# A change to a kernel

A Trainium2 kernel in raw Bass. Each change is traced through the code before it is run; then its result is given, and at the end why.

## The inputs

From the reference program:

~~~python
kernel_name = 'mk_audio_tower_d2_tok_aud1d768_r4_79a2a0'
~~~

The reference program's inputs, by name, type and shape:

~~~text
x: float32 [32, 40000]
L0_tok_mel_filters: float32 [40, 51]
L0_tok_dct: float32 [13, 40]
L0_tok_w_proj: float32 [13, 192]
L0_tok_b_proj: float32 [192]
L0_attn_w_qkv: float32 [576, 192]
L0_attn_b_qkv: float32 [576]
L0_attn_w_proj: float32 [192, 192]
L0_attn_b_proj: float32 [192]
L0_ffn_ln1_g: float32 [192]
L0_ffn_ln1_b: float32 [192]
L0_ffn_qkv_w: float32 [192, 576]
L0_ffn_proj_w: float32 [192, 192]
L0_ffn_proj_b: float32 [192]
L0_ffn_ln2_g: float32 [192]
L0_ffn_ln2_b: float32 [192]
L0_ffn_gate_w: float32 [192, 8]
L0_ffn_gate_b: float32 [8]
L0_ffn_w1: float32 [8, 192, 768]
L0_ffn_b1: float32 [8, 768]
L0_ffn_w2: float32 [8, 768, 192]
L0_ffn_b2: float32 [8, 192]
L1_attn_w_key: float32 [512, 192]
L1_attn_w_value: float32 [512, 192]
L1_attn_w_query: float32 [512, 192]
L1_attn_w_gate: float32 [8, 192]
L1_attn_w_out: float32 [192, 512]
L1_ffn_switch_w: float32 [192, 8]
L1_ffn_switch_b: float32 [8]
L1_ffn_w1: float32 [8, 192, 768]
L1_ffn_b1: float32 [8, 768]
L1_ffn_w2: float32 [8, 768, 192]
L1_ffn_b2: float32 [8, 192]
~~~

## The kernel

This version passes the check below. Parts that the changes do not touch are left out, as marked.

~~~python
# ... lines 1 to 4 stand in the diff
F32 = mybir.dt.float32
BF16 = mybir.dt.bfloat16
I32 = mybir.dt.int32
I16 = mybir.dt.int16
ALU = mybir.AluOpType
ACT = mybir.ActivationFunctionType
AX = mybir.AxisListType
RMAX = bass.bass_isa.ReduceOp.max
B, AUDIO, HOP, FRAME = 32, 40000, 160, 100
S = 1 + (AUDIO - FRAME) // HOP
TR = S // 2
N = B * S
NT = N // TR
BINS = FRAME // 2 + 1
FILTERS, MFCC = 40, 13
D = 192
DH = D // 2
HEADS, HD = 12, 16
GROUPS = HEADS // 4
HPB = 32
PAIRS = HEADS // 2
QK = 2 * GROUPS * 128
QKV = QK + D
# ... lines 28 to 37 left out
BIG = 3.0e38
BITS = 28
MEM_HEADS, MEM = 8, 512
DECAY = 0.95
PARTS_Q, PARTS_K = (0, 0, 0, 1, 1, 2), (0, 1, 2, 0, 1, 0)
STACK = len(PARTS_Q) * HD
# ... lines 44 to 57 left out
    def sb(self, name, shape, dt=F32):
        return self.ctx.enter_context(self.nc.sbuf_tensor(self.prefix + name, shape, dt))
    def ps(self, name, shape, dt=F32):
        return self.ctx.enter_context(self.nc.psum_tensor(self.prefix + name, shape, dt))
    def sem(self, name):
        self.sems.append(self.ctx.enter_context(self.nc.semaphore(self.prefix + name)))
        return self.sems[-1]
class Chain:
    def __init__(self, eng, sem):
        self.eng, self.sem, self.n, self.base = eng, sem, 0, 0
    def start(self, base):
        self.base, self.n = base, 0
    def of(self, ins):
        self.n += 1
        ins.then_inc(self.sem, 1)
        return ins
    def sync(self):
        self.eng.wait_ge(self.sem, self.base + self.n)
    def link(self, ins):
        self.of(ins)
        self.sync()
class Row:
    def __init__(self, b, u, k, first=False):
        self.b, self.u, self.k, self.first = b, u, k, first
def rows(eng, body):
    with eng.Fori(0, B // 2) as i:
        for u in range(2):
            body(Row(i * 2 + u, u, i))
def rows_skewed(eng, first, step, last):
    first(Row(0, 0, 0))
    with eng.Fori(0, B // 2 - 1) as i:
        step(Row(i * 2 + 1, 1, i), Row(i * 2, 0, i))
        step(Row(i * 2 + 2, 0, i + 1), Row(i * 2 + 1, 1, i))
    end = Row(B - 1, 1, B // 2 - 1)
    step(end, Row(B - 2, 0, B // 2 - 1))
    last(end)
def load_store_rows(sp, load, store):
    load(Row(0, 0, 0, first=True))
    load(Row(1, 1, 0, first=True))
# ... lines 97 to 102 left out
def rows_deep(eng, step, depth, n=B):
# ... lines 104 to 122 left out
        self.passed = c.sem(name + "ln_passed")
        self.rstd_ready = c.sem(name + "rstd_ready")
def inverse_root(nc, pool, ln, n):
    pool.wait_ge(ln.ve_ready, n + 1)
    nc.gpsimd.tensor_tensor(ln.rstd[0:TR, :], ln.ve[0:TR, :], ln.half[0:TR, :], ALU.pow).then_inc(ln.rstd_ready, 1)
# ... lines 128 to 136 left out
def norm_apply(nc, dve, src, dst, ln, n):
    dve.wait_ge(ln.rstd_ready, n + 1)
    for t in range(2):
        last = nc.vector.tensor_scalar(dst[0:TR, t, :], src[0:TR, t, :], ln.mv[0:TR, t, 0:1], ln.rstd[0:TR, t:t + 1],
                                       ALU.subtract, ALU.mult)
    return last
# ... lines 143 to 146 left out
def par(keep, name, p=128):
    i = PAR[name]
    return keep["par"][0:p, i:i + 1]
class Scalars:
    def __init__(self, nc, ch, tile, first):
        self.nc, self.ch, self.tile, self.at = nc, ch, tile, first
# ... lines 153 to 180 left out
    both = [s.tt(s.tt(e[:, 0:1], e[:, 1:2], ALU.max), e[:, 2:3], ALU.max) for e in (top, low)]
    s1 = s.scale(*both)
    inv1 = s.inverse(s1, out=col("inv1"))
    zero1 = s.round(s.tt(both[1], inv1, ALU.mult))
    most1 = s.ts(zero1, -1.0, ALU.mult, 255.0, ALU.add)
    s.ts(most1, MAGIC, ALU.add, out=col("top1"))
# ... lines 187 to 190 left out
    s.ts(inv2, s1, ALU.mult, out=cols("ratio_q"))
# ... lines 192 to 199 left out
    s.tt(unit, inv, ALU.mult, out=col("c_a"))
# ... lines 201 to 213 left out
    s.tt(c_int, s.tt(b_half, b_half, ALU.mult), ALU.subtract, out=col("c_rest"))
# ... lines 215 to 217 left out
    scale = s.ts(s.scale(extrema[:, 0:1], extrema[:, 1:2]), 1.0, ALU.mult, out=col(name + "_scale"))
# ... lines 219 to 230 left out
        last = nc.tensor.matmul(ps[0:TR, t, 0:width], xT[:, 1, t * TR:t * TR + TR], w[:, 1, 0:width],
                                start=False, stop=True)
    return last
def project_heads(nc, ps, w, xT, slot, m):
    nc.tensor.matmul(ps[:, slot, 0:S], w[0:DH, 0, m * 128:m * 128 + 128], xT[0:DH, 0, :], start=True, stop=False)
    return nc.tensor.matmul(ps[:, slot, 0:S], w[0:DH + 1, 1, m * 128:m * 128 + 128], xT[:, 1, :], start=False, stop=True)
def project_values(nc, ps, w, xT):
    for t in range(2):
        nc.tensor.matmul(ps[0:TR, t, 0:D], xT[0:DH, 0, t * TR:t * TR + TR], w[0:DH, 0, QK:QKV], start=True, stop=False)
        last = nc.tensor.matmul(ps[0:TR, t, 0:D], xT[:, 1, t * TR:t * TR + TR], w[0:DH + 1, 1, QK:QKV],
                                start=False, stop=True)
    return last
def setup_pass(nc, io, keep):
    with ExitStack() as stack:
        c = Ctx(nc, stack, "setup_")
        amax = c.sb("amax", [128, 2, QKV])
        scale = c.sb("scale", [128, QKV])
# ... lines 248 to 255 left out
        names = ["ident", "padmask", "falling", "tile_start"]
# ... lines 257 to 261 left out
        def _(sp):
            for n in names:
                sp.dma_start(keep[n][:], io[n]).then_inc(loaded, 16)
            sp.dma_start(keep["wqkv"][:], io["wqkv"]).then_inc(loaded, 16)
# ... lines 266 to 283 left out
        def _(dve):
# ... lines 285 to 298 left out
            for h in range(2):
                ch.link(nc.vector.tensor_tensor(keep["wqkv"][0:DH, h, :], q[0:DH, h, :], scale[0:DH, :], ALU.mult))
# ... lines 301 to 303 left out
            ch.link(nc.vector.tensor_copy(keep["identb"][:], keep["ident"][:]))
            ch.link(nc.vector.tensor_copy(keep["tri"][:], tri[:]))
def token_pass(nc, io, keep):
    with ExitStack() as stack:
# ... lines 308 to 315 left out
        dct = c.sb("dct", [FILTERS, MFCC])
        wtok = c.sb("wtok", [MFCC + 1, D])
# ... lines 318 to 324 stand in the diff
        extrema = c.sb("extrema", [128, 6])
        ps_fr = c.ps("ps_fr", [128, 2, 256])
        ps_mel = c.ps("ps_mel", [128, 2, 256])
        ps_h = c.ps("ps_h", [128, 2, 256])
        ps_xT = c.ps("ps_xT", [128, 2, 256])
        ps_qk = c.ps("ps_qk", [128, 6, 256])
        ps_v = c.ps("ps_v", [128, 2, 256])
# ... lines 332 to 343 left out
        passed = c.sem("passed")
        h1_done = c.sem("h1_done")
        h1_stored = [c.sem(f"h1_stored{u}") for u in range(2)]
        xn_ready = c.sem("xn_ready")
# ... lines 348 to 356 stand in the diff
        scalars = c.sem("scalars")
        n_wload = 4
        block = stack.enter_context(nc.Block())
        @block.sync
        def _(sp):
# ... lines 362 to 365 left out
            def load(r):
                b, u = r.b, r.u
                if not r.first:
                    sp.wait_ge(frT_ps, b - 1)
                    sp.sem_inc(passed, 1)
                src = io["x"][b].rearrange("(t p s) -> p t s", t=2, p=TR)[:, :, 0:FRAME]
                sp.dma_start(frames[0:TR, u, :, :], src).then_inc(frames_in[u], 16)
            def store(r):
                b, u = r.b, r.u
                sp.wait_ge(h1_done, b + 2)
                sp.dma_start(io["h1"][b], h1[0:TR, u, :, :]).then_inc(h1_stored[u], 16)
                sp.wait_ge(xnT_ready, b + 1)
                sp.dma_start(io["xnT"][b], xnT[0:DH, u, :, :]).then_inc(xnT_stored[u], 16)
            load_store_rows(sp, load, store)
            for u in range(2):
                sp.wait_ge(h1_stored[u], 16 + 8 * B)
                sp.wait_ge(xnT_stored[u], 16 + 8 * B)
        @block.tensor
        def _(pe):
            pe.wait_ge(loaded, 16 * n_wload)
            pe.wait_ge(inited, 3)
            def front(r):
# ... lines 388 to 404 left out
                def project():
                    pe.wait_ge(mfcc_ready, b + 1)
                    pe.wait_ge(h1_done, b + 1)
                    for t in range(2):
                        last = nc.tensor.matmul(ps_h[0:TR, t, 0:D], mfcc[:, t * TR:t * TR + TR], wtok[:], start=True, stop=True)
                    last.then_inc(h_ps, 1)
                return [transposes, spectrum, filters, cepstrum, project]
            def back(r):
                b, u = r.b, r.u
                def transposes():
                    pe.wait_ge(xn_ready, b + 1)
# ... lines 416 to 439 stand in the diff
                act.sem_inc(xnT_stored[u], 16)
            act.wait_ge(inited, 3)
            def front(r):
# ... lines 443 to 448 left out
                nc.scalar.activation(logmel[:], ps_mel[0:FILTERS, 0, 0:S], ACT.Ln, bias=tiny[0:FILTERS, :]).then_inc(log_ready, 1)
                act.wait_ge(mfcc_ps, b + 1)
                nc.scalar.activation(mfcc[0:MFCC, :], ps_mel[0:MFCC, 1, 0:S], ACT.Copy).then_inc(mfcc_ready, 1)
            def back(r):
                b, u = r.b, r.u
# ... lines 454 to 463 stand in the diff
            nc.gpsimd.memset(mfcc[:], 1.0).then_inc(inited, 1)
            pool.wait_ge(ln.half_ready, 1)
            def body(r):
                b, u = r.b, r.u
                inverse_root(nc, pool, ln, b)
            rows(pool, body)
            pool.wait_ge(acc_ready, 1)
# ... lines 471 to 525 stand in the diff
            nc.vector.tensor_scalar(acc[:, 3:6], acc[:, 3:6], -1.0, None, ALU.mult).then_inc(acc_ready, 1)
            dve.wait_ge(all_ready, 1)
            quantisers_qkv(nc, dve, Chain(dve, scalars), keep["par"], extrema)
def quantise_pass(nc, io, keep):
    with ExitStack() as stack:
        c = Ctx(nc, stack, "quant_")
        xnT = c.sb("xnT", [DH + 1, 2, 2, S])
        x1 = c.sb("x1", [128, 6, S])
        v1 = c.sb("v1", [128, 2, D])
        i1 = c.sb("i1", [128, 6, S], BF16)
        j1 = c.sb("j1", [128, 2, D], BF16)
        x2 = c.sb("x2", [128, 6, S])
        v2 = c.sb("v2", [128, 2, D])
        qk = c.sb("qk", [128, 2, 6, S], BF16)
        v = c.sb("v", [128, 2, 2, D], BF16)
        row_max = c.sb("row_max", [128, 2, 2 * HEADS])
        least = c.sb("least", [128, PAIRS])
        ext = c.sb("ext", [128, 2])
        acc = c.sb("acc", [128, 2])
        extrema = c.sb("extrema", [128, 2])
        ps_qk = c.ps("ps_qk", [128, 6, 256])
        ps_v = c.ps("ps_v", [128, 2, 256])
        ps_s = c.ps("ps_s", [128, 2, 2, 2, 256])
        passed = c.sem("passed")
# ... lines 550 to 555 stand in the diff
        i1_ready = c.sem("i1_ready")
        x2_ready = c.sem("x2_ready")
        qk_ready = c.sem("qk_ready")
        v_ready = c.sem("v_ready")
        scores_ps = c.sem("scores_ps")
        pair_done = c.sem("pair_done")
        row_max_ready = c.sem("row_max_ready")
        chain = c.sem("chain")
        acc_ready = c.sem("acc_ready")
        all_ready = c.sem("all_ready")
        scalars = c.sem("scalars")
# ... lines 567 to 597 stand in the diff
                pe.wait_ge(pair_done, r.b * PAIRS + (p + 1))
                for e in range(2):
                    g, at = (2 * p + e) // 4, HPB * ((2 * p + e) % 4)
                    for t in range(2):
# ... lines 602 to 633 stand in the diff
            pool.wait_ge(acc_ready, 1)
            nc.gpsimd.partition_all_reduce(extrema[:], acc[:], 128, RMAX).then_inc(all_ready, 1)
        @block.vector
        def _(dve):
            ch = Chain(dve, chain)
            ch.of(nc.vector.memset(acc[:, 0:1], -BIG))
            ch.of(nc.vector.memset(acc[:, 1:2], BIG))
            ch.sync()
            def first_quantiser(r):
                dve.wait_ge(x1_done, r.b + 2)
                nc.vector.tensor_scalar(i1[:], x1[:], par(keep, "top1"), MAGIC, ALU.min, ALU.subtract)
                dve.wait_ge(v1_done, r.b + 2)
                nc.vector.tensor_scalar(j1[0:TR], v1[0:TR], par(keep, "top1", TR), MAGIC, ALU.min, ALU.subtract)\
# ... lines 647 to 659 stand in the diff
                nc.vector.tensor_reduce(least[0:TR, p:p + 1], s_, AX.XYZ, ALU.min).then_inc(pair_done, 1)
            def row_end(r):
                ch.sync()
                dve.wait_ge(pair_done, r.b * PAIRS + (PAIRS + 2))
                nc.vector.tensor_reduce(ext[0:TR, 0:1], row_max[0:TR, r.u, :], AX.X, ALU.max).then_inc(row_max_ready, 1)
                ch.of(nc.vector.tensor_reduce(ext[0:TR, 1:2], least[0:TR, :], AX.X, ALU.min))
                ch.sync()
                dve.wait_ge(row_max_ready, r.b + 1)
                ch.of(nc.vector.tensor_tensor(acc[0:TR, 0:1], acc[0:TR, 0:1], ext[0:TR, 0:1], ALU.max))
# ... lines 669 to 694 stand in the diff
def lagged(r, before, p, lag):
    if p >= lag:
        return r, p - lag
    return (before, PAIRS + p - lag) if before is not None else None
def integer_softmax_pass(nc, io, keep):
    with ExitStack() as stack:
        c = Ctx(nc, stack, "isoft_")
        unit = [128, 2, 2, 2, S]
        qk = c.sb("qk", [128, 2, 6, S], BF16)
        v = c.sb("v", [128, 2, 2, D], BF16)
        vf = c.sb("vf", [128, 2, 2, HEADS, HD + 1])
        maxima = c.sb("maxima", [128, B, 2 * HEADS])
        rounded = c.sb("rounded", [128, B, 2 * HEADS])
        steps = c.sb("steps", [128, B, 2 * HEADS], BF16)
# ... lines 709 to 721 left out
        ext = c.sb("ext", [128, 2])
        acc = c.sb("acc", [128, 2])
        extrema = c.sb("extrema", [128, 2])
# ... lines 725 to 734 left out
        v_ready = c.sem("v_ready")
        mcol_ready = c.sem("mcol_ready")
        passed = c.sem("passed")
# ... lines 738 to 752 left out
        stored = [c.sem(f"stored{u}") for u in range(2)]
        chain = c.sem("chain")
        acc_ready = c.sem("acc_ready")
        all_ready = c.sem("all_ready")
# ... lines 757 to 759 left out
        def _(sp):
            sp.dma_start(maxima[0:TR], io["row_max"].rearrange("b p h -> p b h")).then_inc(maxima_in, 16)
            def load(r):
                if not r.first:
                    sp.wait_ge(scores_ps, r.b * PAIRS - PAIRS)
                    sp.sem_inc(passed, 1)
                    sp.wait_ge(v_ready, r.b - 1)
                    sp.sem_inc(passed, 1)
                sp.dma_start(qk[:, r.u], io["qk"][r.b]).then_inc(rows_in[r.u], 16)
                sp.dma_start(v[0:TR, r.u], io["v"][r.b]).then_inc(rows_in[r.u], 16)
            def store(r):
                sp.wait_ge(o_ready, r.b + 1)
                sp.dma_start(io["o"][r.b], o[0:TR, r.u]).then_inc(stored[r.u], 16)
            load_store_rows(sp, load, store)
            for u in range(2):
                sp.wait_ge(stored[u], 16 + 8 * B)
        @block.tensor
        def _(pe):
            pe.sem_inc(unit_pv, 2)
            pe.sem_inc(pv_done, 2)
            def scores(r, p):
# ... lines 781 to 783 left out
                pe.wait_ge(d0_done, r.b * PAIRS + (p + 1))
# ... lines 785 to 790 left out
                for e in range(2):
                    g, at = (2 * p + e) // 4, HPB * ((2 * p + e) % 4)
                    for i in range(2):
                        last = nc.tensor.matmul(ps_s[0:TR, p % 2, e, i, 0:S],
                                                qk[at:at + HPB, r.u, GROUPS + g, i * TR:i * TR + TR],
                                                qk[at:at + HPB, r.u, g, :], start=True, stop=True)
                last.then_inc(scores_ps, 1)
            def values(r, p):
                if p == 0:
                    pe.wait_ge(v_ready, r.b + 1)
                    pe.wait_ge(o_read, r.b + 1)
                pe.wait_ge(e_done, r.b * PAIRS + (p + 3))
# ... lines 803 to 811 left out
                if p == PAIRS - 1:
                    pe.wait_ge(unit_pv, r.b * PAIRS + (PAIRS + 2))
                    pe.sem_inc(pv_done, 1)
# ... lines 815 to 824 stand in the diff
            act.sem_inc(e_done, 2)
            act.sem_inc(o_read, 2)
# ... lines 827 to 829 left out
            nc.scalar.activation(rounded[0:TR], maxima[0:TR], ACT.Identity, scale=par(keep, "c_a", TR),
                                 bias=keep["magic"][0:TR, :]).then_inc(rounded_ready, 1)
            def quantise(r, p):
                n = r.b * PAIRS + (p + 1)
                act.wait_ge(scores_ps, n)
                nc.scalar.activation(t[0:TR, p % 2], ps_s[0:TR, p % 2, :, :, 0:S], ACT.Identity,
                                     scale=par(keep, "c_a", TR), bias=keep["magic"][0:TR, :]).then_inc(t_ready, 1)
            def round_k(r, p):
                act.wait_ge(kf_ready, r.b * PAIRS + (p + 1))
                nc.scalar.activation(k[0:TR, p % 2], kf[0:TR, p % 2], ACT.Identity,
                                     bias=keep["magic"][0:TR, :]).then_inc(k_ready, 1)
            def square(r, p):
                act.wait_ge(rem_ready, r.b * PAIRS + (p + 1))
                nc.scalar.activation(sq[0:TR, p % 2], rem[0:TR, p % 2], ACT.Square,
                                     bias=par(keep, "b_half", TR)).then_inc(sq_ready, 1)
            def step(r, before):
                for p in range(PAIRS):
                    quantise(r, p)
                    for f, lag in ((round_k, 1), (square, 2)):
                        at = lagged(r, before, p, lag)
                        if at:
                            f(*at)
            def last(r):
                round_k(r, PAIRS - 1)
                square(r, PAIRS - 2)
                square(r, PAIRS - 1)
            rows_skewed(act, lambda r: step(r, None), step, last)
        @block.gpsimd
        def _(pool):
# ... lines 859 to 861 left out
            def prepare(r):
# ... lines 863 to 868 left out
                last.then_inc(v_ready, 1)
            def divide(r, p):
                pool.wait_ge(d_ready, r.b * PAIRS + (p + 1))
# ... lines 872 to 874 left out
            def power(r, p):
                pool.wait_ge(k_ready, r.b * PAIRS + (p + 1))
# ... lines 877 to 887 left out
            def first(r):
                prepare(r)
                work(r, None, range(mid))
            def step(r, before):
                prepare(r)
                work(before, None, range(mid, PAIRS))
                work(r, before, range(mid))
            def last(r):
                work(r, None, range(mid, PAIRS))
                power(r, PAIRS - 1)
# ... lines 898 to 967 left out
            def last(r):
                remainder(r, PAIRS - 1)
                exponential(r, PAIRS - 2)
                exponential(r, PAIRS - 1)
                ch.start(r.b * per_row + ahead)
                normalise(r)
# ... lines 974 to 984 left out
        scale = c.sb("scale", [128, D])
        bias = c.sb("bias", [128, D])
        scaled = c.sb("scaled", [128, 2, 2, D])
        y = c.sb("y", [128, 2, 2, D])
        ext = c.sb("ext", [128, 2])
        acc = c.sb("acc", [128, 2])
        extrema = c.sb("extrema", [128, 2])
# ... lines 992 to 994 left out
        passed = c.sem("passed")
# ... lines 996 to 1003 left out
        stored = [c.sem(f"stored{u}") for u in range(2)]
        chain = c.sem("chain")
        acc_ready = c.sem("acc_ready")
        all_ready = c.sem("all_ready")
# ... lines 1008 to 1012 left out
            def load(r):
                if not r.first:
                    sp.wait_ge(x_ready, r.b - 1)
                    sp.sem_inc(passed, 1)
                sp.dma_start(o[0:TR, r.u], io["o"][r.b]).then_inc(o_in[r.u], 16)
            def store(r):
                sp.wait_ge(y_ready, r.b + 1)
                sp.dma_start(io["y"][r.b], y[0:TR, r.u]).then_inc(stored[r.u], 16)
# ... lines 1021 to 1032 left out
            def project(r):
                pe.wait_ge(oiT_ready, r.b + 1)
                pe.wait_ge(scaled_done, r.b + 1)
                for t in range(2):
                    for h in range(2):
                        last = nc.tensor.matmul(ps_y[0:TR, r.u, t, 0:D], oiT[:, r.u, h, t * TR:t * TR + TR],
                                                keep["wp"][:, h, :], start=(h == 0), stop=(h == 1))
                last.then_inc(y_ps, 1)
            def step(r, before):
                transposes(r)
                project(before)
# ... lines 1044 to 1059 left out
            def step(r, before):
                scale_in(r)
                copy(before)
# ... lines 1063 to 1095 left out
            def step(r, before):
                round_in(r)
                finish(before)
# ... lines 1099 to 1102 left out
def softmax_attention_pass(nc, io, keep):
    with ExitStack() as stack:
# ... lines 1105 to 1110 left out
        h1 = c.sb("h1", [128, 2, 2, D])
# ... lines 1112 to 1119 left out
        part = [c.sb(f"part_{n}", [128, 2, 2, D], BF16) for n in "hml"]
        stacks = c.sb("stacks", [128, 2, 2, HEADS, len(PARTS_Q), HD], BF16)
        qk = c.sb("qk", [STACK, 2, 2, HEADS, 2, TR], BF16)
# ... lines 1123 to 1129 left out
        x2 = c.sb("x2", [128, 2, D])
# ... lines 1131 to 1134 left out
        ln1, ln2, ln3 = (NormTiles(c, f"n{i}_") for i in range(1, 4))
# ... lines 1136 to 1140 left out
        ps_v = ps_k[:].rearrange("p (t d) -> p t d", t=2)
# ... lines 1142 to 1145 left out
        V_JOB = 4
# ... lines 1147 to 1149 left out
        passed = c.sem("passed")
# ... lines 1151 to 1153 left out
        stored = [c.sem(f"stored{u}") for u in range(2)]
# ... lines 1155 to 1178 left out
        x2_ready = c.sem("x2_ready")
# ... lines 1180 to 1238 left out
            def scores(r, h):
                if h == 0:
                    pe.wait_ge(k_done, r.b * K_JOBS + (K_JOBS + 1))
                pe.wait_ge(p_done, unit(r, h) + 1)
                for t in range(2):
                    last = nc.tensor.matmul(ps_s[0:TR, h % 2, t, 0:S], qk[:, r.u, 0, h, t, :],
                                            qk[:, r.u, 1, h].rearrange("p t s -> p (t s)"), start=True, stop=True)
                last.then_inc(scores_ps, 1)
# ... lines 1247 to 1417 left out
            def step(r, q1, b1, b2):
                for row, ln in ((r, ln1), (r, ln2), (b2, ln3)):
                    if row is not None:
                        inverse_root(nc, pool, ln, row.b)
                if r is not None:
                    stack(r)
# ... lines 1424 to 1575 left out
        first = c.sb("first", [128, NT])
# ... lines 1577 to 1585 left out
        chain = c.sem("chain")
# ... lines 1587 to 1589 left out
        stored = c.sem("stored")
# ... lines 1591 to 1637 left out
        passed = c.sem("passed")
        block = stack.enter_context(nc.Block())
        per_row = 32 * choices
        @block.sync
        def _(sp):
            def load(r):
                if not r.first:
                    sp.wait_ge(sent[r.u], r.k * per_row)
                    sp.sem_inc(passed, 1)
                sp.dma_start(x[0:TR, r.u], io[source][r.b]).then_inc(rows_in[r.u], 16)
                sp.dma_start(slots[0:TR, r.u], io["slots"][r.b][:, 0:2 * choices]).then_inc(rows_in[r.u], 16)
# ... lines 1649 to 1672 left out
        b2 = c.sb("b2", [128, EXPERTS, D])
# ... lines 1674 to 1685 left out
        passed = c.sem("passed")
# ... lines 1687 to 1695 left out
        stored = [c.sem(f"stored{u}") for u in range(2)]
# ... lines 1697 to 1727 left out
                    last = nc.tensor.transpose(ps_x[0:DH, i, 0:SLOTS], x[:, r.u, i * DH:i * DH + DH], keep["ident"][:])
# ... lines 1729 to 1807 left out
def memory_pass(nc, io, keep):
    with ExitStack() as stack:
# ... lines 1810 to 1835 left out
        ln1, ln2 = NormTiles(c, "n1_"), NormTiles(c, "n2_")
# ... lines 1837 to 1843 left out
        passed = c.sem("passed")
        rows_in = [c.sem(f"rows_in{u}") for u in range(2)]
        outputs_in = [c.sem(f"outputs_in{u}") for u in range(2)]
        stored = [c.sem(f"stored{u}") for u in range(2)]
# ... lines 1848 to 1904 left out
        def _(pe):
# ... lines 1906 to 1908 left out
            def project(ps, w, m):
                for half in range(2):
                    last = nc.tensor.matmul(ps, w[:, half, m * 128:m * 128 + 128], xT[:, half, :],
                                            start=(half == 0), stop=(half == 1))
                return last
# ... lines 1914 to 1953 left out
            def step(r, b1, b2):
                for h in range(MEM_HEADS):
# ... lines 1956 to 1971 left out
                    if b2 is not None and h == 6:
                        pe.wait_ge(logits_done, b2.b + 1)
                        pe.wait_ge(x5_ready, b2.b + 2)
                        turn_tokens(nc, ps_c, x5[:, b2.u], ident).then_inc(x5T_ps, 1)
# ... lines 1976 to 1980 left out
        def _(act):
# ... lines 1982 to 1990 left out
            def remember():
# ... lines 1992 to 1998 left out
                nc.scalar.activation(gate[0:TR], ps_s[0:TR, 0, :].rearrange("p (t e) -> p t e", t=2)[:, :, 0:MEM_HEADS],
                                     ACT.Exp, scale=-1.0).then_inc(gate_exp, 1)
# ... lines 2001 to 2016 left out
            rows_deep(act, step, 3)
        @block.gpsimd
        def _(pool):
            nc.gpsimd.memset(x5T[DH:DH + 1], 1.0).then_inc(ones_ready, 1)
            pool.wait_ge(ones_ready, 1)
            for ln in (ln1, ln2):
# ... lines 2023 to 2028 stand in the diff
                        pool.sem_inc(passed, 1)
                    pool.wait_ge(rows_in[a.u], a.k * 48 + 48)
                    pool.sem_inc(passed, 1)
                    for i in range(4):
# ... lines 2033 to 2041 stand in the diff
            cha, chc = Chain(dve, chain_a), Chain(dve, chain_c)
            a_count, c_count = 9, 4
            dve.wait_ge(loaded, 16 * len(loads))
            def remember():
                dve.wait_ge(gate_exp, 1)
                ch = Chain(dve, gate_exp)
# ... lines 2048 to 2065 left out
            def stage_a(r, h):
                if h == 0:
# ... lines 2068 to 2073 left out
                    for n in range(2):
                        for t in range(2):
                            ins = nc.vector.scalar_tensor_tensor(
# ... lines 2077 to 2084 left out
                if h == 2:
                    dve.wait_ge(xT_ps, r.b + 1)
                    norm_apply(nc, dve, h3, xl, ln1, r.b).then_inc(xl_ready, 1)
# ... lines 2088 to 2108 left out
            def step(r, b1, b2):
                for h in range(MEM_HEADS):
                    if b2 is not None:
                        stage_c(b2, h)
                    if b1 is not None:
                        weigh(b1, h)
                    if r is not None:
                        stage_a(r, h)
# ... lines 2117 to 2127 left out
        first = c.sb("first", [128, NT])
# ... lines 2129 to 2143 left out
        chain = c.sem("chain")
# ... lines 2145 to 2150 left out
        stored = c.sem("stored")
# ... lines 2152 to 2236 left out
        part = c.sb("part", [128, 2, 2, D])
# ... lines 2238 to 2241 left out
        stored = [c.sem(f"stored{u}") for u in range(2)]
        passed = c.sem("passed")
# ... lines 2244 to 2256 left out
            def store(r):
                sp.wait_ge(out_ready, r.b + 1)
                sp.sem_inc(passed, 1)
                sp.dma_start(io["out"][r.b].rearrange("(t p) d -> p t d", t=2), out[0:TR, r.u]).then_inc(stored[r.u], 16)
# ... lines 2261 to 2309 left out
        keep = {
            "ident": c.sb("ident", [128, 128]),
            "identb": c.sb("identb", [128, 128], BF16),
            "padmask": c.sb("padmask", [128, 1]),
            "magic": c.sb("magic", [128, 1]),
            "tri": c.sb("tri", [128, 128], BF16),
# ... lines 2316 to 2319 left out
            "par": c.sb("par", [128, 128]),
            "wqkv": c.sb("wqkv", [DH + 1, 2, QKV]),
# ... lines 2322 to 2338 left out
def halves(w, bias=None):
# ... lines 2340 to 2351 left out
    w1, b1, w2, b2 = (x[prefix + n] for n in names)
# ... lines 2353 to 2365 left out
    padmask = np.where(np.arange(128) % HPB < HD, 0.0, BIG)[:, None]
# ... lines 2367 to 2413 left out
    io = {n: nc.dram_tensor(f"in_{n}", a.shape, mybir.dt.from_np(a.dtype), kind="ExternalInput").ap()
          for n, a in arrays.items()}
# ... lines 2416 to 2419 left out
~~~

## The check

Each version is built for the chip and then run in the instruction-level simulator with its race detector on. The run must end, and the outputs must be finite and agree with the reference within bounds. A version can fail by a data race, a semaphore race, a deadlock, NaN or inf, wrong values, a read of memory that it has not written, or a refusal by the build. The simulator fills memory that was never written with NaN and refuses most reads of bytes that still belong to an earlier tile.

## Change 1, to the kernel above

~~~diff
--- before.py
+++ after.py
@@ -1,4 +1,5 @@
 from contextlib import ExitStack
+from itertools import zip_longest
 import numpy as np
 import concourse.bass as bass
 from concourse import mybir
@@ -318,7 +319,7 @@
         tiny = c.sb("tiny", [128, 1])
         h1 = c.sb("h1", [128, 2, 2, D])
         ln = NormTiles(c)
-        xn = c.sb("xn", [128, 2, D])
+        xn = c.sb("xn", [128, 2, 2, D])
         xnT = c.sb("xnT", [DH + 1, 2, 2, S])
         ext = c.sb("ext", [128, 6])
         acc = c.sb("acc", [128, 6])
@@ -348,9 +349,10 @@
         xT_ps = c.sem("xT_ps")
         xnT_ready = c.sem("xnT_ready")
         xnT_stored = [c.sem(f"xnT_stored{u}") for u in range(2)]
-        qkv_ps = c.sem("qkv_ps")
-        qkv_free = c.sem("qkv_free")
-        chain = c.sem("chain")
+        part_ps = c.sem("part_ps")
+        part_done = c.sem("part_done")
+        chain_f = c.sem("chain_f")
+        chain_b = c.sem("chain_b")
         pads_out = c.sem("pads_out")
         acc_ready = c.sem("acc_ready")
         all_ready = c.sem("all_ready")
@@ -416,24 +418,27 @@
                     for half_ in range(2):
                         for t in range(2):
                             last = nc.tensor.transpose(ps_xT[0:DH, half_, t * TR:t * TR + TR],
-                                                       xn[0:TR, t, half_ * DH:half_ * DH + DH], keep["ident"][0:TR, 0:TR])
+                                                       xn[0:TR, u, t, half_ * DH:half_ * DH + DH], keep["ident"][0:TR, 0:TR])
                     last.then_inc(xT_ps, 1)
-                def heads(g):
+                def heads(i, part):
                     def do():
-                        if g == 0:
+                        if part == 0:
                             pe.wait_ge(xnT_ready, b + 1)
-                            pe.wait_ge(qkv_free, b + 1)
-                        for m in (2 * g, 2 * g + 1):
-                            project_heads(nc, ps_qk, keep["wqkv"], xnT[:, u], m, m)
+                        pe.wait_ge(part_done, b * 3 + (part + 1))
+                        for m in range(i * GROUPS, i * GROUPS + GROUPS):
+                            last = project_heads(nc, ps_qk, keep["wqkv"], xnT[:, u], m, m)
+                        last.then_inc(part_ps, 1)
                     return do
                 def values():
-                    project_values(nc, ps_v, keep["wqkv"], xnT[:, u]).then_inc(qkv_ps, 1)
-                return [transposes, heads(0), heads(1), heads(2), values]
-            def mixed(r, before):
-                for f, g in zip(back(before), front(r)):
-                    f()
-                    g()
-            rows_skewed(pe, lambda r: [f() for f in front(r)], mixed, lambda r: [f() for f in back(r)])
+                    pe.wait_ge(part_done, b * 3 + 2)
+                    project_values(nc, ps_v, keep["wqkv"], xnT[:, u]).then_inc(part_ps, 1)
+                return [transposes, heads(0, 0), values, heads(1, 2)]
+            def step(r, b1, b2):
+                for f, g in zip_longest(back(b2) if b2 is not None else [], front(r) if r is not None else []):
+                    for job in (f, g):
+                        if job is not None:
+                            job()
+            rows_deep(pe, step, 3)
         @block.scalar
         def _(act):
             for u in range(2):
@@ -454,10 +459,12 @@
                 act.wait_ge(xT_ps, b + 1)
                 act.wait_ge(xnT_stored[u], r.k * 16 + 16)
                 nc.scalar.activation(xnT[0:DH, u, :, :], ps_xT[0:DH, :, 0:S], ACT.Copy).then_inc(xnT_ready, 1)
-            def mixed(r, before):
-                back(before)
-                front(r)
-            rows_skewed(act, front, mixed, back)
+            def step(r, b1, b2):
+                if b2 is not None:
+                    back(b2)
+                if r is not None:
+                    front(r)
+            rows_deep(act, step, 3)
         @block.gpsimd
         def _(pool):
             nc.gpsimd.memset(ln.half[:], -0.5).then_inc(ln.half_ready, 1)
@@ -471,55 +478,49 @@
             nc.gpsimd.partition_all_reduce(extrema[:], acc[:], 128, RMAX).then_inc(all_ready, 1)
         @block.vector
         def _(dve):
-            ch = Chain(dve, chain)
+            chf, chb = Chain(dve, chain_f), Chain(dve, chain_b)
             for u in range(2):
                 dve.sem_inc(h1_stored[u], 16)
             dve.sem_inc(h1_done, 1)
-            dve.sem_inc(qkv_free, 1)
+            dve.sem_inc(part_done, 3)
             nc.vector.memset(tiny[:], 1e-6).then_inc(inited, 1)
-            ch.of(nc.vector.memset(ext[:, 0:3], -BIG))
-            ch.of(nc.vector.memset(ext[:, 3:6], BIG))
-            ch.of(nc.vector.memset(acc[:, 0:3], -BIG))
-            ch.of(nc.vector.memset(acc[:, 3:6], BIG))
+            chb.of(nc.vector.memset(ext[:, 0:3], -BIG))
+            chb.of(nc.vector.memset(ext[:, 3:6], BIG))
+            chb.of(nc.vector.memset(acc[:, 0:3], -BIG))
+            chb.of(nc.vector.memset(acc[:, 3:6], BIG))
             nc.vector.memset(xnT[DH:DH + 1, :, :, :], 1.0).then_inc(inited, 1)
-            ch.sync()
+            chb.sync()
             ahead, in_front, in_back = 4, 4, 5
             def front(r):
                 b, u = r.b, r.u
+                chf.start(b * in_front)
                 dve.wait_ge(h_ps, b + 1)
                 dve.wait_ge(h1_stored[u], r.k * 16 + 16)
                 nc.vector.tensor_copy(h1[0:TR, u, :, :], ps_h[0:TR, :, 0:D]).then_inc(h1_done, 1)
                 dve.wait_ge(h1_done, b + 2)
-                norm_stats(nc, dve, ch, h1[:, u], ln)
-                norm_apply(nc, dve, h1[:, u], xn, ln, b).then_inc(xn_ready, 1)
+                norm_stats(nc, dve, chf, h1[:, u], ln)
+                norm_apply(nc, dve, h1[:, u], xn[:, u], ln, b).then_inc(xn_ready, 1)
+                assert chf.n == in_front
             def back(r):
                 b, u = r.b, r.u
-                dve.wait_ge(qkv_ps, b + 1)
-                for op, at in ((ALU.max, 0), (ALU.min, 3)):
-                    ch.of(nc.vector.tensor_reduce(ext[:, at:at + 2], ps_qk[:, :, 0:S].rearrange("p (a g) s -> p a g s", a=2),
-                                                  AX.XY, op))
-                    last = nc.vector.tensor_reduce(ext[0:TR, at + 2:at + 3], ps_v[0:TR, :, 0:D], AX.XY, op)
-                    if op == ALU.max:
-                        ch.of(last)
-                    else:
-                        last.then_inc(qkv_free, 1)
-                ch.sync()
-                dve.wait_ge(qkv_free, b + 2)
-                ch.of(nc.vector.tensor_tensor(acc[:, 0:3], acc[:, 0:3], ext[:, 0:3], ALU.max))
-                ch.of(nc.vector.tensor_tensor(acc[:, 3:6], acc[:, 3:6], ext[:, 3:6], ALU.min))
-                ch.sync()
-            def mixed(r, before):
-                ch.start(r.b * (in_front + in_back) + (ahead - in_back))
-                back(before)
-                front(r)
-                assert ch.n == in_front + in_back
-            def first(r):
-                front(r)
-                assert ch.n == ahead + in_front
-            def last(r):
-                ch.start(ahead + B * in_front + (B - 1) * in_back)
-                back(r)
-            rows_skewed(dve, first, mixed, last)
+                chb.start(b * in_back + ahead)
+                for n, (source, p, at) in enumerate(((ps_qk[:, 0:GROUPS, 0:S], 128, 0), (ps_v[0:TR, :, 0:D], TR, 2),
+                                                     (ps_qk[:, GROUPS:2 * GROUPS, 0:S], 128, 1))):
+                    dve.wait_ge(part_ps, b * 3 + (n + 1))
+                    chb.of(nc.vector.tensor_reduce(ext[0:p, at:at + 1], source, AX.XY, ALU.max))
+                    nc.vector.tensor_reduce(ext[0:p, at + 3:at + 4], source, AX.XY, ALU.min).then_inc(part_done, 1)
+                chb.sync()
+                dve.wait_ge(part_done, b * 3 + 6)
+                chb.of(nc.vector.tensor_tensor(acc[:, 0:3], acc[:, 0:3], ext[:, 0:3], ALU.max))
+                chb.of(nc.vector.tensor_tensor(acc[:, 3:6], acc[:, 3:6], ext[:, 3:6], ALU.min))
+                chb.sync()
+                assert chb.n == in_back
+            def step(r, b1, b2):
+                if b2 is not None:
+                    back(b2)
+                if r is not None:
+                    front(r)
+            rows_deep(dve, step, 3)
             nc.vector.tensor_scalar(acc[:, 0:2], acc[:, 0:2], keep["padmask"][:, 0:1], None, ALU.subtract).then_inc(pads_out, 1)
             nc.vector.tensor_scalar(acc[:, 3:5], acc[:, 3:5], keep["padmask"][:, 0:1], None, ALU.add).then_inc(pads_out, 1)
             dve.wait_ge(pads_out, 2)
@@ -550,6 +551,7 @@
         inited = c.sem("inited")
         xnT_in = [c.sem(f"xnT_in{u}") for u in range(2)]
         stored = [c.sem(f"stored{u}") for u in range(2)]
+        max_stored = [c.sem(f"max_stored{u}") for u in range(2)]
         qkv_ps = c.sem("qkv_ps")
         x1_done = c.sem("x1_done")
         v1_done = c.sem("v1_done")
@@ -567,31 +569,40 @@
         block = stack.enter_context(nc.Block())
         @block.sync
         def _(sp):
-            def load(r):
-                if not r.first:
-                    sp.wait_ge(qkv_ps, r.b - 1)
+            def step(l, a, r, b1):
+                if l is not None:
+                    if not (isinstance(l.b, int) and l.b < 2):
+                        sp.wait_ge(qkv_ps, l.b - 1)
+                        sp.sem_inc(passed, 1)
+                    sp.dma_start(xnT[0:DH, l.u, :, :], io["xnT"][l.b]).then_inc(xnT_in[l.u], 16)
+                if r is not None:
+                    sp.wait_ge(qk_ready, r.b + 1)
                     sp.sem_inc(passed, 1)
-                sp.dma_start(xnT[0:DH, r.u, :, :], io["xnT"][r.b]).then_inc(xnT_in[r.u], 16)
-            def store(r):
-                sp.wait_ge(qk_ready, r.b + 1)
-                sp.dma_start(io["qk"][r.b], qk[:, r.u, :, :]).then_inc(stored[r.u], 16)
-                sp.wait_ge(v_ready, r.b + 1)
-                sp.dma_start(io["v"][r.b], v[0:TR, r.u, :, :]).then_inc(stored[r.u], 16)
-                sp.wait_ge(row_max_ready, r.b + 1)
-                sp.dma_start(io["row_max"][r.b], row_max[0:TR, r.u, :]).then_inc(stored[r.u], 16)
-            load_store_rows(sp, load, store)
+                    sp.dma_start(io["qk"][r.b], qk[:, r.u, :, :]).then_inc(stored[r.u], 16)
+                    sp.wait_ge(v_ready, r.b + 1)
+                    sp.sem_inc(passed, 1)
+                    sp.dma_start(io["v"][r.b], v[0:TR, r.u, :, :]).then_inc(stored[r.u], 16)
+                if b1 is not None:
+                    sp.wait_ge(row_max_ready, b1.b + 1)
+                    sp.sem_inc(passed, 1)
+                    sp.dma_start(io["row_max"][b1.b], row_max[0:TR, b1.u, :]).then_inc(max_stored[b1.u], 16)
+            rows_deep(sp, step, 4)
             for u in range(2):
-                sp.wait_ge(stored[u], 48 + 24 * B)
+                sp.wait_ge(stored[u], 32 + 16 * B)
+                sp.wait_ge(max_stored[u], 16 + 8 * B)
         @block.tensor
         def _(pe):
             pe.wait_ge(inited, 1)
-            def project(r):
-                pe.wait_ge(xnT_in[r.u], r.k * 16 + 16)
-                pe.wait_ge(x1_done, r.b + 1)
-                for m in range(6):
-                    project_heads(nc, ps_qk, keep["wqkv"], xnT[:, r.u], m, m)
-                pe.wait_ge(v1_done, r.b + 1)
-                project_values(nc, ps_v, keep["wqkv"], xnT[:, r.u]).then_inc(qkv_ps, 1)
+            def project(r, n):
+                if n < 3:
+                    if n == 0:
+                        pe.wait_ge(xnT_in[r.u], r.k * 16 + 16)
+                        pe.wait_ge(x1_done, r.b + 1)
+                    for m in (2 * n, 2 * n + 1):
+                        project_heads(nc, ps_qk, keep["wqkv"], xnT[:, r.u], m, m)
+                else:
+                    pe.wait_ge(v1_done, r.b + 1)
+                    project_values(nc, ps_v, keep["wqkv"], xnT[:, r.u]).then_inc(qkv_ps, 1)
             def scores(r, p):
                 if p == 0:
                     pe.wait_ge(qk_ready, r.b + 1)
@@ -602,32 +613,35 @@
                         last = nc.tensor.matmul(ps_s[0:TR, p % 2, e, t, 0:S], qk[at:at + HPB, r.u, g, t * TR:t * TR + TR],
                                                 qk[at:at + HPB, r.u, GROUPS + g, :], start=True, stop=True)
                 last.then_inc(scores_ps, 1)
-            def step(r, before):
-                scores(before, 0)
-                scores(before, 1)
-                project(r)
-                for p in range(2, PAIRS):
-                    scores(before, p)
-            rows_skewed(pe, project, step, lambda r: [scores(r, p) for p in range(PAIRS)])
+            def step(a, r, b1):
+                for p in range(PAIRS):
+                    if b1 is not None:
+                        scores(b1, p)
+                    if a is not None and 1 <= p < 5:
+                        project(a, p - 1)
+            rows_deep(pe, step, 3)
         @block.scalar
         def _(act):
             act.sem_inc(x1_done, 1)
             act.sem_inc(v1_done, 1)
             act.sem_inc(pair_done, 2)
             for u in range(2):
-                act.sem_inc(stored[u], 48)
-            def body(r):
-                magic, inv1 = keep["magic"], par(keep, "inv1")
-                act.wait_ge(qkv_ps, r.b + 1)
-                nc.scalar.activation(x1[:], ps_qk[:, :, 0:S], ACT.Identity, scale=inv1, bias=magic[:]).then_inc(x1_done, 1)
-                nc.scalar.activation(v1[0:TR], ps_v[0:TR, :, 0:D], ACT.Identity, scale=par(keep, "inv1", TR),
-                                     bias=magic[0:TR, :]).then_inc(v1_done, 1)
-                act.wait_ge(i1_ready, r.b + 1)
-                nc.scalar.activation(x2[:, 0:3, :], i1[:, 0:3, :], ACT.Identity, scale=par(keep, "ratio_q"), bias=magic[:])
-                nc.scalar.activation(x2[:, 3:6, :], i1[:, 3:6, :], ACT.Identity, scale=par(keep, "ratio_k"), bias=magic[:])
-                nc.scalar.activation(v2[0:TR], j1[0:TR], ACT.Identity, scale=par(keep, "ratio_v", TR),
-                                     bias=magic[0:TR, :]).then_inc(x2_ready, 1)
-            rows(act, body)
+                act.sem_inc(stored[u], 32)
+                act.sem_inc(max_stored[u], 16)
+            magic, inv1 = keep["magic"], par(keep, "inv1")
+            def step(a, r, b1):
+                if r is not None:
+                    act.wait_ge(i1_ready, r.b + 1)
+                    nc.scalar.activation(x2[:, 0:3, :], i1[:, 0:3, :], ACT.Identity, scale=par(keep, "ratio_q"), bias=magic[:])
+                    nc.scalar.activation(x2[:, 3:6, :], i1[:, 3:6, :], ACT.Identity, scale=par(keep, "ratio_k"), bias=magic[:])
+                    nc.scalar.activation(v2[0:TR], j1[0:TR], ACT.Identity, scale=par(keep, "ratio_v", TR),
+                                         bias=magic[0:TR, :]).then_inc(x2_ready, 1)
+                if a is not None:
+                    act.wait_ge(qkv_ps, a.b + 1)
+                    nc.scalar.activation(x1[:], ps_qk[:, :, 0:S], ACT.Identity, scale=inv1, bias=magic[:]).then_inc(x1_done, 1)
+                    nc.scalar.activation(v1[0:TR], ps_v[0:TR, :, 0:D], ACT.Identity, scale=par(keep, "inv1", TR),
+                                         bias=magic[0:TR, :]).then_inc(v1_done, 1)
+            rows_deep(act, step, 3)
         @block.gpsimd
         def _(pool):
             nc.gpsimd.memset(xnT[DH:DH + 1, :, :, :], 1.0).then_inc(inited, 1)
@@ -647,13 +661,15 @@
                     .then_inc(i1_ready, 1)
             def second_quantiser(r):
                 dve.wait_ge(x2_ready, r.b + 1)
-                dve.wait_ge(stored[r.u], r.k * 48 + 48)
+                dve.wait_ge(stored[r.u], r.k * 32 + 32)
                 nc.vector.tensor_scalar(qk[:, r.u, 0:3, :], x2[:, 0:3, :], par(keep, "top_q"), MAGIC, ALU.min, ALU.subtract)
                 nc.vector.tensor_scalar(qk[:, r.u, 3:6, :], x2[:, 3:6, :], par(keep, "top_k"), MAGIC, ALU.min, ALU.subtract)\
                     .then_inc(qk_ready, 1)
                 nc.vector.tensor_scalar(v[0:TR, r.u], v2[0:TR], par(keep, "top_v", TR), MAGIC, ALU.min, ALU.subtract)\
                     .then_inc(v_ready, 1)
             def pair(r, p):
+                if p == 0:
+                    dve.wait_ge(max_stored[r.u], r.k * 16 + 16)
                 dve.wait_ge(scores_ps, r.b * PAIRS + (p + 1))
                 s_ = ps_s[0:TR, p % 2, :, :, 0:S]
                 ch.of(nc.vector.tensor_reduce(row_max[0:TR, r.u, 4 * p:4 * p + 4], s_, AX.X, ALU.max))
@@ -669,26 +685,20 @@
                 ch.of(nc.vector.tensor_tensor(acc[0:TR, 1:2], acc[0:TR, 1:2], ext[0:TR, 1:2], ALU.min))
                 ch.sync()
             ahead, per_row = 2, PAIRS + 3
-            def first(r):
-                first_quantiser(r)
-                second_quantiser(r)
-            def step(r, before):
-                ch.start(before.b * per_row + ahead)
-                pair(before, 0)
-                pair(before, 1)
-                first_quantiser(r)
-                pair(before, 2)
-                second_quantiser(r)
-                for p in range(3, PAIRS):
-                    pair(before, p)
-                row_end(before)
-                assert ch.n == per_row
-            def last(r):
-                ch.start(r.b * per_row + ahead)
+            def step(a, r, b1):
+                if r is not None:
+                    first_quantiser(r)
+                if b1 is not None:
+                    ch.start(b1.b * per_row + ahead)
                 for p in range(PAIRS):
-                    pair(r, p)
-                row_end(r)
-            rows_skewed(dve, first, step, last)
+                    if b1 is not None:
+                        pair(b1, p)
+                    if r is not None and p == 2:
+                        second_quantiser(r)
+                if b1 is not None:
+                    row_end(b1)
+                    assert ch.n == per_row
+            rows_deep(dve, step, 3)
             nc.vector.tensor_scalar(acc[:, 1:2], acc[:, 1:2], -1.0, None, ALU.mult).then_inc(acc_ready, 1)
             dve.wait_ge(all_ready, 1)
             quantiser_scores(nc, dve, Chain(dve, scalars), keep["par"], extrema)
@@ -815,10 +825,10 @@
             def step(r, before):
                 for p in range(PAIRS):
                     scores(r, p)
-                    at = lagged(r, before, p, 3)
+                    at = lagged(r, before, p, 4)
                     if at:
                         values(*at)
-            rows_skewed(pe, lambda r: step(r, None), step, lambda r: [values(r, p) for p in range(3, PAIRS)])
+            rows_skewed(pe, lambda r: step(r, None), step, lambda r: [values(r, p) for p in range(2, PAIRS)])
         @block.scalar
         def _(act):
             act.sem_inc(d0_done, 2)
@@ -2023,6 +2033,8 @@
                 nc.gpsimd.memset(ln.half[:], -0.5).then_inc(ln.half_ready, 1)
                 pool.wait_ge(ln.half_ready, 1)
             def step(a, r, b1, b2):
+                if r is not None:
+                    inverse_root(nc, pool, ln1, r.b)
                 if a is not None:
                     if not (isinstance(a.b, int) and a.b < 2):
                         pool.wait_ge(h3_ready, a.b - 1)
@@ -2033,9 +2045,8 @@
                         nc.gpsimd.indirect_dma_start(gathered[0:TR, a.u, i, :], None, io["slot_out"],
                                                      bass.IndirectOffsetOnAxis(ap=slots[0:TR, a.u, i:i + 1], axis=0))\
                             .then_inc(outputs_in[a.u], 16)
-                for row, ln in ((r, ln1), (b2, ln2)):
-                    if row is not None:
-                        inverse_root(nc, pool, ln, row.b)
+                if b2 is not None:
+                    inverse_root(nc, pool, ln2, b2.b)
             rows_deep(pool, step, 4)
         @block.vector
         def _(dve):
~~~

### Trace

1. Hunks in order.
- Import of `zip_longest`.
- Token pass: `xn` becomes [128,2,2,D]. `qkv_ps`, `qkv_free`, `chain` become `part_ps`, `part_done`, `chain_f`, `chain_b`.
- Token PE, ACT, DVE: `rows_skewed` (lag 1) becomes `rows_deep(...,3)` with the back half at `b2`. Q, V and K parts are signalled separately.
- Quantise pass: new `max_stored`. SP uses depth 4; PE, ACT and DVE use depth 3.
- Integer softmax PE: values lag 3 becomes 4.
- Memory pool: `inverse_root` for `ln1` moves ahead of the gathers.

2. The body of `rows_deep` is left out. `step(r, b1, b2)` at depth 3 and `step(a, r, b1, b2)` at depth 4 already serve the memory pass, with `None` at the ends and `isinstance(a.b, int) and a.b < 2` for the opening rows. Trip j is taken as rows j, j-1, j-2.

3. Token PE trip j: back(j-2) and front(j) interleave as transposes, transposes; heads(0,0), spectrum; values, filters; heads(1,2), cepstrum; nothing, project. `front` has five jobs and `back` four, so `zip_longest` keeps `project`.

4. `part_done` starts at 3. Row b: Q waits 3b+1, V 3b+2, K 3b+3. DVE's increments for row b give 3b+4, 3b+5, 3b+6. Q of row 1 waits 4, the completion of row 0's Q min reduction. Its max reduction is earlier on DVE, but is it finished by then? DVE is strict FIFO in starting and passes elements through one pipe, with a DRAIN between operations. The old code had the same max/min pairing, with max on the chain and min on `qkv_free`; for `at == 0` the `ps_qk` max was followed by later reductions before the release. The max finishes reading before the min, which is an equally long stream behind it on the same FIFO. That ordering is of reads against another engine's write, and no data visibility is needed.

5. PSUM banks: `ps_qk` is [128,6,256] fp32, 6 KiB, two slots per 2 KiB bank. Q is m 0..2, K is m 3..5. Slots 2 and 3 lie in one bank. Could PE write slot 3 while DVE reads slot 2, or the reverse? K of row b, m=3, waits `part_done` at 3b+3, which means only row b-1's K is reduced. The Q reduction of row b on DVE waits `part_ps` 3b+1 and reads slots 0, 1 and 2. PE proceeds: Q(b), spectrum(b+2), V(b), filters, K(b). K(b) needs `part_done` ≥ 3b+3, which row b-1's third increment supplies, so nothing requires row b's Q reduction (3b+4) to be over. DVE can be reading slot 2 in bank 1 while PE writes slot 3 in bank 1, all four quadrants of each.

6. Is something else holding them apart? Between Q(b) and K(b) PE runs spectrum(b+2) and filters(b+2). The filters job is left out, but would wait on ACT's work for row b+2, itself dependent on PE's spectrum. ACT's trip does back(b) then front(b+2), neither of which waits on DVE's `back(b)`. On DVE, back(b) comes before front(b+2). So filters(b+2) depends on nothing DVE does after Q(b)'s reduction; `project` of row b+2 comes after K(b). The V job waits 3b+2, also row b-1. No edge orders K(b)'s write of slot 3 after the Q reduction of row b.

7. Correction check on the counts: `part_done` waits 3b+1 for part 0, 3b+2 for V, `b * 3 + (part + 1)` = 3b+3 for part 2. With the initial 3 and rows 0..b-1 complete the count is 3+3b. So all three waits need at most 3b+3, confirming step 6. At b=0 all pass on the initial 3.

8. The reverse pairing: Q(b+1) writes slot 2 after 3b+4, which holds once Q(b) is reduced; K(b)'s reduction (3b+6) may still be reading slots 3..5. Q(b+1) follows transposes(b+1) and `xnT_ready`, and also follows project(b+2), which waits `mfcc_ready` and `h1_done` ≥ b+3. That is row b+1's h1 copy, made in an earlier DVE trip (row b+2's own copy would bring b+4), so it does not require K(b) to be reduced either. But transposes(b+1) waits `xn_ready` for row b+1, again an earlier trip. The overlap is open here too.

9. Is sharing a bank an error under the check? The Trainium skill states that two different engines, one of them TensorE writing, in the same bank × quadrant collide even at disjoint columns. Whether the race detector works by bank or by bytes matters: the bytes of slot 2 and slot 3 are disjoint. The check's description counts a PSUM bank conflict among data races. Does the passing code avoid this elsewhere? Old token code released `ps_qk` whole through `qkv_free`; quantise waits `x1_done` for all six; `ps_s` there is [128,2,2,2,256], with p%2 selecting separate 4 KiB regions of two banks. `ps_mel` puts filters in slot 0 and cepstrum in slot 1 of one bank, but cepstrum follows ACT's logmel read by dependency. So the printed old code keeps engines off a shared bank.

10. Bank alignment: the tensors declared are `ps_fr`, `ps_mel`, `ps_h`, `ps_xT` at 2 KiB each, `ps_qk` 6 KiB, `ps_v` 2 KiB: 16 KiB in all, so every bank is used and `ps_qk` starts on a bank boundary if allocated in order. Slots 2|3 then do share a bank.

11. Remaining token lines. `xn[:, u]` double buffer: front(j) writes u=j%2 after back(j-2)'s reductions, which depend on transposes(j-2) reading the same half; closed by `part_ps`. `ext` min outputs are covered by `part_done, b * 3 + 6`. Chains: front 4 per row from 0; back 3+2=5 with `ahead` 4 memsets. Both match.

12. Quantise: `stored` has 32 initially and 32 per row, so `r.k * 32 + 32` gates reuse; the final 32+16·32 matches. `max_stored` 16+16k matches, final 16+8·32. PE project(a,n) for row j sits beside scores(j-2); ACT step does x2 of row j-1, then x1 of row j after `qkv_ps`. x1 of row j overwrites while DVE `first_quantiser(j-1)` read it: ACT first waits `i1_ready` j, closing it. V's own read precedes that increment. `i1` is rewritten by first_quantiser(j) only after `x1_done` j+2, behind x2(j) on ACT in FIFO order.

13. Softmax lag 4: the tail `range(2, PAIRS)` covers pairs 2..5, consistent. scores(r,p) waits `d0_done`, values(r,p) `e_done`; delaying values by one pair needs slack in unseen DVE lines, with two initial credits. Memory pool: ln1's root before gathers only reorders; each keeps its waits.

14. Forecast: the remaining hunks count out. The split of `ps_qk` into three-slot halves crosses bank 1, and the per-part semaphore lets TensorE write slot 3 while VectorE reads slot 2. With spectrum, V and filters between, actual overlap is a matter of timing, but no printed edge forbids it, and 32 rows give many chances. A PSUM bank conflict is the likeliest first failure; a detector that orders by bytes only would let it through.

Verdict before the run: it fails with a data race (chance of passing: 42 in 100).

### Result

The version failed with a data race.

~~~text
PsumBankConflict: PSUM bank conflict (core 0): PE WRITE(tok_ps_qk) and the earlier DVE READ(tok_ps_qk) both use PSUM bank 5, partitions 0-31, and nothing orders them: the earlier instruction is DVE instruction #45 and engine PE is only synchronized with DVE instructions through #35.
Prior Instruction I-574 : DVE TensorReduce out=[dt.float32@tok_ext_set+3:[[6, 128], [1, 1]]] in=[dt.float32@tok_ps_qk_set:[[1536, 128], [256, 3], [1, 250]]] op=AluOpType.min axis=AxisListType.XY  update:S[tok_part_done]++1
Current Instruction I-308 :  PE Matmult wait:S[tok_part_done]>=R[PE_tmp_305] out=[dt.float32@tok_ps_qk_set+768:[[1536, 128], [1, 250]]] in=[dt.float32@tok_xnT_set:[[1000, 96], [1, 250]], dt.float32@kept_wqkv_set+384:[[1920, 96], [1, 128]]] start_tensor_calc=True stop_tensor_calc=False tile_size=(128, 128) tile_position=(0, 0) 
~~~

## Trying a fix

Steps 5 to 8 found it: DVE #45 is the Q minimum over slots 0 to 2, and PE's write at offset 768 is K's slot 3, both in bank 5; PE knew DVE only through #35. `part_done` must order both directions.

~~~diff
--- before.py
+++ after.py
@@ -425,5 +425,5 @@
                         if part == 0:
                             pe.wait_ge(xnT_ready, b + 1)
-                        pe.wait_ge(part_done, b * 3 + (part + 1))
+                        pe.wait_ge(part_done, b * 3 + (part // 2 + 3))
                         for m in range(i * GROUPS, i * GROUPS + GROUPS):
                             last = project_heads(nc, ps_qk, keep["wqkv"], xnT[:, u], m, m)
~~~

Q now waits for 3b+3, the previous row's K reductions; K waits for 3b+4, this row's Q reductions. V keeps its own bank and its count. No cycle appears: DVE's Q reduction needs only Q's `part_ps`, and earlier DVE fronts need only earlier PE projects. The main remaining risk is a fault in a later pass that this failure hid, such as the softmax lag of 4 against left-out DVE lines. Chance of passing: 84 in 100.

The patched version passed the check.

The run confirms that the two new waits clear the conflict; the patched version was not run on a chip. It does not test Q's wait alone. The patch cures the fault and gives up overlap between one job's projection and the other's reduction. The forecast's "earlier DVE fronts need only earlier PE projects" is false: `front` also waits for `h1_stored[u]` and, in `norm_apply`, `rstd_ready`. The fear over the left-out softmax lines was a guess.

## Why change 1 failed

The rule is the check's bank conflict. The Trainium skill agrees: TensorE and VectorE accesses in one bank × quadrant collide even at disjoint columns. Before the change, DVE read `ps_qk` only after the row's one `qkv_ps`, raised behind all its projections, and PE wrote the next row only after the row's one `qkv_free`, so a part boundary inside a bank did no harm. On a chip, accesses that overlapped would raise the collision error and could return wrong data (not run).

The trace in hindsight. The forecast was right, and steps 5 to 7 decided it. Step 9's doubt is settled: the checker goes by bank. Its sentence that the check's description counts a PSUM bank conflict among data races is false: that text names a data race but no PSUM bank, and only the result shows the conflict classed as one.

Step 4, "max on the chain and min on `qkv_free`", is false for `ps_qk`: both its reductions were on the chain, and of the reductions only the `ps_v` minimum raised `qkv_free`. Step 12, "behind x2(j) on ACT", is false: it is x2(j-1), since x2(j) needs what `first_quantiser(j)` produces.

Step 2 on the trip order, step 6 on filters, step 9 on `ps_mel` and step 13 on slack rest on left-out lines. Step 8's reverse overlap, Q(b+1) against K(b)'s reduction, is left open by the printed waits, but part of PE's and ACT's `front` is left out and the message does not name it; in the patched version Q's wait closes it.

To carry over. When the ready or release signal of a PSUM tensor is split into per-part signals, lay the parts out in separate 2 KiB banks, or check that every access to a part is ordered against every other engine's access to any bank × quadrant it shares, even at disjoint columns.
